# A change to a kernel

A Trainium2 kernel in Tile for eight cores. Each change is traced through the code before it is run; then its result is given, and at the end why.

## The inputs

From the reference program:

~~~python
kernel_name = 'mk_xattn_ffn_d2_seqx_r8_c8e7ea'
~~~

The reference program's inputs, by name, type and shape, before any split over the cores:

~~~text
x: bfloat16 [8, 128, 256]
ctx_2048: bfloat16 [8, 128, 256]
L0_xattn_ssm_kernel: bfloat16 [16, 256]
L0_xattn_D: bfloat16 [16]
L0_ffn_Wr: bfloat16 [256, 8]
L0_ffn_Wg: bfloat16 [8, 256, 256]
L0_ffn_Wu: bfloat16 [8, 256, 256]
L0_ffn_Wd: bfloat16 [8, 256, 256]
L1_xattn_theta_w: bfloat16 [64, 128]
L1_xattn_theta_b: bfloat16 [64]
L1_xattn_phi_w: bfloat16 [64, 128]
L1_xattn_phi_b: bfloat16 [64]
L1_xattn_g_w: bfloat16 [64, 128]
L1_xattn_g_b: bfloat16 [64]
L1_xattn_ln_gamma: bfloat16 [64, 256]
L1_xattn_ln_beta: bfloat16 [64, 256]
L1_xattn_out_w: bfloat16 [128, 64]
L1_xattn_out_b: bfloat16 [128]
L1_ffn_gate_w: bfloat16 [32, 256]
L1_ffn_w11: bfloat16 [32, 128, 256]
L1_ffn_w33: bfloat16 [32, 128, 256]
L1_ffn_w22: bfloat16 [32, 256, 128]
L1_ffn_sw1: bfloat16 [256, 256]
L1_ffn_sw2: bfloat16 [256, 256]
L1_ffn_sw3: bfloat16 [256, 256]
~~~

## The kernel

This version passes the check below.

~~~python
from concourse import mybir
import concourse.bass as bass
from concourse.kernels.custom_comms import mesh
A = mybir.ActivationFunctionType
O = mybir.AluOpType
X = mybir.AxisListType.X
BF = mybir.dt.bfloat16
HF = mybir.dt.float16
F32 = mybir.dt.float32
G = [list(range(8))]
S8 = ("core_a", "core_b", "hbm")
def input_shard_spec():
    r = {n: (S8, None, None) for n in ("x", "ctx_2048", "L1_ffn_w11", "L1_ffn_w33", "L1_ffn_w22")}
    for n in ("L1_ffn_sw1", "L1_ffn_sw3", "L1_ffn_sw2"):
        r[n] = (S8, None)
    return r
def kernel(tc, ins, outs):
    nc = tc.nc
    E = mybir.EngineType
    with tc.tile_pool(name="sb", bufs=1) as sb, tc.tile_pool(name="wk", bufs=2) as wk, tc.tile_pool(
        name="ps", bufs=2, space=bass.MemoryType.PSUM
    ) as ps, tc.tile_pool(name="acc", bufs=1, space=bass.MemoryType.PSUM) as accp, tc.tile_pool(
        name="dr", bufs=1, space=bass.MemoryType.DRAM
    ) as dr:
        wallA = sb.tile([128, 8, 4, 4, 128], BF, name="wallA")
        wallB = sb.tile([128, 8, 4, 256], BF, name="wallB")
        wallS = sb.tile([128, 8, 2, 96], BF, name="wallS")
        every = sb.tile([128, 8, 256], BF, name="every")
        with tc.collective(
            replica_groups=G, shared_outs=[wallA[:], wallB[:], wallS[:], every[:]], sems=5
        ) as co, tc.manual_schedule(engines={E.PE, E.Activation, E.Pool, E.DVE, E.SP}):
            body(tc, ins, outs, sb, wk, ps, accp, dr, wallA, wallB, wallS, every, co)
def body(tc, ins, outs, sb, wk, ps, accp, dr, wallA, wallB, wallS, every, co):
    nc = tc.nc
    V, S, P, T = nc.vector, nc.scalar, nc.gpsimd, nc.tensor
    ld = nc.sync.dma_start
    cnt = [0]
    def mtile(shape, dt, tag="m"):
        cnt[0] += 1
        return ps.tile(shape, dt, name=f"pm{cnt[0]}", tag=tag)
    def sbt(name, shape, dt):
        return sb.tile(shape, dt, name=name)
    ssm = ins["L0_xattn_ssm_kernel"]
    pad = dr.tile([16, 384], BF, name="pad")
    zr = sbt("zr", [16, 128], BF)
    V.memset(zr[:], 0.0)
    nc.scalar.dma_start(pad[:, 128:384], ssm[:, :])
    ctx = sbt("ctx", [128, 256], BF)
    ld(ctx[:], ins["ctx_2048"][0])
    ld(pad[:, 0:128], zr[:])
    x0 = sbt("x0", [128, 256], BF)
    ld(x0[:], ins["x"][0])
    raw = {}
    for n in ("w11", "w33", "w22"):
        raw[n] = sbt("raw" + n, [128, 4 * 256], BF)
    for n in ("w11", "w33"):
        ld(raw[n][:].rearrange("p (e d) -> p e d", e=4), ins["L1_ffn_" + n].rearrange("e i d -> i e d"))
    TT = sbt("TT", [128, 16, 256], BF)
    p_ap = pad[:, :]
    for k in range(4):
        src = bass.AP(p_ap.tensor, p_ap.offset + 1 + k * 4 * 384, [[1, 128], [384, 4], [1, 256]])
        ld(TT[:, k * 4 : k * 4 + 4, :], src)
    ld(
        raw["w22"][:].rearrange("p (e c i) -> p e c i", e=4, c=2),
        ins["L1_ffn_w22"].rearrange("e (c p) i -> p e c i", p=128),
    )
    shst = sbt("shst", [128, 256], BF)
    for k, n in enumerate(("sw1", "sw3", "sw2", "gate_w")):
        ld(shst[k * 32 : k * 32 + 32, :], ins["L1_ffn_" + n][:, :])
    thph = sbt("thph", [128, 128], BF)
    ld(thph[0:64, :], ins["L1_xattn_theta_w"][:, :])
    ld(thph[64:128, :], ins["L1_xattn_phi_w"][:, :])
    wr = sbt("wr", [128, 2, 8], BF)
    ld(wr[:], ins["L0_ffn_Wr"].rearrange("(c p) e -> p c e", p=128))
    Wg, Wu, Wd = (sbt(n, [128, 8, 2, 256], BF) for n in ("Wg", "Wu", "Wd"))
    for half in range(2):
        for t, n in ((Wg, "L0_ffn_Wg"), (Wu, "L0_ffn_Wu"), (Wd, "L0_ffn_Wd")):
            ld(t[:, half * 4 : half * 4 + 4], ins[n][half * 4 : half * 4 + 4].rearrange("e (c p) i -> p e c i", p=128))
    ident = sbt("ident", [128, 128], BF)
    P.memset(ident[:], 1.0)
    P.affine_select(ident[:], ident[:], pattern=[[-1, 128]], compare_op=O.is_equal, fill=0.0, base=0, channel_multiplier=1)
    Dc = sbt("Dc", [128, 1], BF)
    P.dma_start(Dc[:], ins["L0_xattn_D"][:].unsqueeze(1).to_broadcast([16, 8]))
    bd = sbt("bd", [128, 16, 8], BF)
    P.memset(bd[:], 1.0)
    P.affine_select(bd[:], bd[:], pattern=[[-8, 16], [0, 8]], compare_op=O.is_ge, fill=0.0, base=0, channel_multiplier=1)
    P.affine_select(bd[:], bd[:], pattern=[[8, 16], [0, 8]], compare_op=O.is_ge, fill=0.0, base=7, channel_multiplier=-1)
    mhalf = sbt("mhalf", [128, 1], F32)
    V.memset(mhalf[:], -0.5)
    ones64 = sbt("ones64", [64, 64], F32)
    V.memset(ones64[:], 1.0 / 64.0)
    dmy = sbt("dmy", [128, 4], F32)
    S.activation(dmy[:, 0:1], mhalf[:], A.Silu)
    identh = sbt("identh", [128, 128], HF)
    V.tensor_copy(identh[:], ident[:])
    ident256 = sbt("ident256", [128, 128], BF)
    V.tensor_scalar(ident256[:], ident[:], 256.0, None, op0=O.mult)
    ident16 = sbt("ident16", [128, 128], BF)
    V.tensor_scalar(ident16[:], ident[:], 16.0, None, op0=O.mult)
    def layernorm(src, dst, k, down=1.0):
        st = sbt(f"st{k}", [128, 6], F32)
        V.bn_stats(st[:], src)
        mv = sbt(f"mv{k}", [128, 2], F32)
        V.bn_aggr(mv[:], st[:])
        ve = sbt(f"ve{k}", [128, 1], F32)
        V.tensor_scalar(ve[:], mv[:, 1:2], 1e-5, down * down, op0=O.add, op1=O.mult)
        rs = sbt(f"rs{k}", [128, 1], F32)
        P.tensor_tensor(rs[:], ve[:], mhalf[:], op=O.pow)
        return lambda: V.tensor_scalar(dst, src, mv[:, 0:1], rs[:], op0=O.subtract, op1=O.mult)
    def transpose2(src, name, copy):
        pt = mtile([128, 2, 128], HF)
        for c in range(2):
            T.transpose(pt[:, c, :], src[:, c * 128 : (c + 1) * 128], identh[:])
        d = sbt(name, [128, 2, 128], HF)
        copy(d[:], pt[:])
        return d
    crev = sbt("crev", [128, 2, 128], BF)
    V.tensor_copy(crev[:, 0, :], ctx[:, 127::-1])
    V.tensor_copy(crev[:, 1, :], ctx[:, 255:127:-1])
    ctp = mtile([128, 2, 128], F32)
    for c in range(2):
        T.matmul(ctp[:, c, :], crev[:, c, :], ident[:], start=True, stop=True)
    ctxT = sbt("ctxT", [128, 2, 128], HF)
    S.mul(ctxT[:], ctp[:], 0.25)
    q = sbt("q", [128, 256], HF)
    lnq = layernorm(x0[:], q[:], 0, 16.0)
    kv = [sbt(f"kv{c}", [128, 16, 8, 8], HF) for c in range(2)]
    def mkkv(e, c, hf):
        cc = ctxT[:, c, hf * 64 : hf * 64 + 64].rearrange("p (h i) -> p h i", i=8)
        e.tensor_tensor(
            kv[c][:, hf * 8 : hf * 8 + 8],
            cc.unsqueeze(3).to_broadcast([128, 8, 8, 8]),
            cc.unsqueeze(2).to_broadcast([128, 8, 8, 8]),
            op=O.mult,
        )
    mkkv(V, 0, 0)
    lnq()
    mkkv(P, 1, 1)
    mkkv(V, 1, 0)
    mkkv(V, 0, 1)
    qT = transpose2(q, "qT", S.copy)
    ownA = sbt("ownA", [128, 4, 4, 128], BF)
    ownB = sbt("ownB", [128, 4, 256], BF)
    for hf in range(2):
        pt = mtile([128, 2, 4, 128], BF, tag="gu"[hf])
        for k in range(2):
            for w in range(2):
                for dc in range(2):
                    o = (hf * 2 + k) * 256 + dc * 128
                    T.transpose(pt[:, k, w * 2 + dc, :], raw[("w11", "w33")[w]][:, o : o + 128], ident[:])
        S.copy(ownA[:, hf * 2 : hf * 2 + 2], pt[:])
    wq = sbt("wq", [128, 256], HF)
    P.tensor_tensor(wq[:], ctx[:], q[:], op=O.mult)
    gwn = sbt("gwn", [64, 128], BF)
    P.dma_start(gwn[:], ins["L1_xattn_g_w"][:, :])
    outw = sbt("outw", [128, 64], BF)
    P.dma_start(outw[:], ins["L1_xattn_out_w"][:, :])
    sm = {}
    for n, r in (("theta_b", 64), ("out_b", 128), ("phi_b", 64), ("g_b", 64)):
        sm[n] = sbt(n, [r, 1], BF)
        P.dma_start(sm[n][:], ins["L1_xattn_" + n][:].unsqueeze(1))
    gamma, beta = sbt("gamma", [64, 256], BF), sbt("beta", [64, 256], BF)
    P.dma_start(gamma[:], ins["L1_xattn_ln_gamma"][:, :])
    P.dma_start(beta[:], ins["L1_xattn_ln_beta"][:, :])
    bdD = sbt("bdD", [128, 128], BF)
    V.tensor_scalar(bdD[:], bd[:].rearrange("p a b -> p (a b)"), Dc[:], None, op0=O.mult)
    dps = mtile([128, 256], F32)
    T.matmul(dps[:], bdD[:], wq[:], start=True, stop=True)
    dsb = sbt("dsb", [128, 256], HF)
    S.copy(dsb[:], dps[:])
    dt_ = sbt("dt_", [128, 256], HF)
    P.tensor_tensor(dt_[:], dsb[:], ctx[:], op=O.mult)
    x1p = accp.tile([128, 256], F32, name="x1p", tag="acc")
    T.matmul(x1p[:], ident[:], x0[:], start=True, stop=False, skip_group_check=True)
    prod = sbt("prod", [128, 2, 8, 16, 8], HF)
    for hf in range(2):
        for lc in range(2):
            yt = mtile([128, 8, 8, 8], F32, tag="g" if lc == 0 else "u")
            for h in range(8):
                hh = hf * 8 + h
                o = yt[:, h].rearrange("p i j -> p (i j)")
                r0 = kv[0][:, hh].rearrange("p i j -> p (i j)")
                r1 = kv[1][:, hh].rearrange("p i j -> p (i j)")
                if lc == 0:
                    T.matmul(o, TT[:, hh, 0:128], r0, start=True, stop=True)
                else:
                    T.matmul(o, TT[:, hh, 128:256], r0, start=True, stop=False)
                    T.matmul(o, TT[:, hh, 0:128], r1, start=False, stop=True)
            qv = qT[:, lc, hf * 64 : hf * 64 + 64].rearrange("p (h i) -> p h i", i=8)
            V.tensor_tensor(
                prod[:, lc, :, hf * 8 : hf * 8 + 8, :].rearrange("p i h j -> p h i j"),
                yt[:],
                qv.unsqueeze(3).to_broadcast([128, 8, 8, 8]),
                op=O.mult,
            )
    pt = mtile([128, 4, 256], BF, tag="g")
    for k in range(4):
        for c in range(2):
            o = k * 256 + c * 128
            T.transpose(pt[:, k, c * 128 : c * 128 + 128], raw["w22"][:, o : o + 128], ident[:])
    S.copy(ownB[:], pt[:])
    T.matmul(x1p[:], ident16[:], dt_[:], start=False, stop=False, skip_group_check=True)
    for lc in range(2):
        for i in range(8):
            T.matmul(
                x1p[:, lc * 128 : lc * 128 + 128],
                prod[:, lc, i].rearrange("p h j -> p (h j)"),
                ident256[:],
                start=False,
                stop=(i == 7),
                skip_group_check=True,
            )
    x1 = sbt("x1", [128, 256], F32)
    xn1 = sbt("xn1", [128, 256], HF)
    ln1 = layernorm(x1p[:], xn1[:], 1)
    S.copy(x1[:], x1p[:])
    ln1()
    def bcast(dst, src_, k, pat):
        co.remote_dma_broadcast_einops(dst, src_, remote_sem=co.sems[k], repeat=pat)
        co.wait_inc(co.sems[k], 16, acquire=[dst])
    for k in range(2):
        bcast(wallA[:, :, 2 * k : 2 * k + 2], ownA[:, 2 * k : 2 * k + 2], k, "R p k a f -> S p R k a f")
    bcast(wallB[:], ownB[:], 2, "R p a f -> S p R a f")
    xn1T = transpose2(xn1, "xn1T", V.tensor_copy)
    lp = mtile([128, 8], F32)
    for c in range(2):
        T.matmul(lp[:], xn1T[:, c, :], wr[:, c, :], start=(c == 0), stop=(c == 1))
    def up0(e2):
        gp = mtile([128, 2, 2, 128], F32, tag="g")
        up = mtile([128, 2, 2, 128], F32, tag="u")
        for W, pt in ((Wg, gp), (Wu, up)):
            for e in range(2):
                for c in range(2):
                    for hc in range(2):
                        T.matmul(
                            pt[:, c, e, :],
                            W[:, e2 * 2 + e, hc, c * 128 : c * 128 + 128],
                            xn1T[:, hc, :],
                            start=(hc == 0),
                            stop=(hc == 1),
                        )
        return gp, up
    lg = sbt("lg", [128, 8], F32)
    V.tensor_copy(lg[:], lp[:])
    m8 = sbt("m8", [128, 8], F32)
    V.max(m8[:], lg[:])
    nb = sbt("nb", [128, 1], F32)
    V.tensor_scalar(nb[:], m8[:, 0:1], m8[:, 1:2], -0.5, op0=O.add, op1=O.mult)
    th0 = sbt("th0", [128, 8], F32)
    S.activation(th0[:], lg[:], A.Tanh, bias=nb[:])
    sel = sbt("sel", [128, 8], F32)
    V.tensor_scalar(sel[:], lg[:], m8[:, 1:2], 0.5, op0=O.is_ge, op1=O.mult)
    c0 = sbt("c0", [128, 8], HF)
    V.scalar_tensor_tensor(c0[:], th0[:], 1.0, sel[:], op0=O.add, op1=O.mult)
    cb0 = sbt("cb0", [128, 8, 128], BF)
    y0 = accp.tile([128, 256], F32, name="y0", tag="acc2")
    fl = lambda t: t[:].rearrange("p c e t -> p c (e t)")
    def silu0(gp):
        sg = wk.tile([128, 2, 2, 128], BF, name="sg", tag="sg")
        S.activation(sg[:], gp[:], A.Silu)
        return sg
    def act0(e2, sg, up):
        cbv = cb0[:, e2 * 2 : e2 * 2 + 2, :].rearrange("p e t -> p (e t)").unsqueeze(1).to_broadcast([128, 2, 256])
        hu = wk.tile([128, 2, 2, 128], BF, name="hu", tag="hu")
        V.scalar_tensor_tensor(fl(hu), fl(sg), 7.0, cbv, op0=O.min, op1=O.mult)
        hc_ = wk.tile([128, 2, 2, 128], BF, name="hc_", tag="hc_")
        V.scalar_tensor_tensor(hc_[:], hu[:], -7.0, up[:], op0=O.max, op1=O.mult)
        return hc_
    def down0(e2, hc_):
        for e in range(2):
            for c in range(2):
                T.matmul(
                    y0[:],
                    hc_[:, c, e, :],
                    Wd[:, e2 * 2 + e, c, :],
                    start=(e2 == 0 and e == 0 and c == 0),
                    stop=(e2 == 3 and e == 1 and c == 1),
                )
    def cbc0(qd):
        cp = mtile([128, 4, 128], F32)
        for e in range(4):
            T.matmul(cp[:, e, :], c0[:, qd * 4 + e : qd * 4 + e + 1].to_broadcast([128, 128]), ident[:], start=True, stop=True)
        S.copy(cb0[:, qd * 4 : qd * 4 + 4, :], cp[:])
    p0 = up0(0)
    s0 = silu0(p0[0])
    p1 = up0(1)
    cbc0(0)
    s1 = silu0(p1[0])
    h0 = act0(0, s0, p0[1])
    p2 = up0(2)
    cbc0(1)
    h1 = act0(1, s1, p1[1])
    s2 = silu0(p2[0])
    p3 = up0(3)
    down0(0, h0)
    h2 = act0(2, s2, p2[1])
    s3 = silu0(p3[0])
    down0(1, h1)
    S.activation(dmy[:, 1:2], s3[:, 0, 0, 0:1], A.Exp)
    h3 = act0(3, s3, p3[1])
    smp = mtile([128, 576], BF)
    T.transpose(smp[:, 0:128], thph[:], ident[:])
    T.transpose(smp[:, 128:192], gwn[:], ident[:64, :64])
    for dc in range(2):
        T.transpose(smp[:, 192 + dc * 128 : 320 + dc * 128], shst[:, dc * 128 : dc * 128 + 128], ident[:])
    T.transpose(smp[:64, 448:576], outw[:], ident[:])
    smT = sbt("smT", [128, 192], BF)
    S.copy(smT[:], smp[:, 0:192])
    thp = mtile([64, 256], F32)
    T.matmul(thp[:], smT[:, 0:64], ctx[:], start=True, stop=True)
    down0(2, h2)
    ownS = sbt("ownS", [128, 2, 96], BF)
    gaT = sbt("gaT", [128, 2, 32], BF)
    shv = smp[:, 192:448].rearrange("p (a f) -> p a f", a=2)
    S.copy(ownS[:], shv[:, :, 0:96])
    S.copy(gaT[:], shv[:, :, 96:128])
    outwT = sbt("outwT", [64, 128], BF)
    S.copy(outwT[:], smp[:64, 448:576])
    theta = sbt("theta", [64, 256], HF)
    S.activation(theta[:], thp[:], A.Identity, bias=sm["theta_b"][:])
    ctxb = sbt("ctxb", [128, 256], F32)
    P.tensor_scalar(ctxb[:], ctx[:], sm["out_b"][:], None, op0=O.add)
    bcast(wallS[:], ownS[:], 3, "R p a f -> S p R a f")
    down0(3, h3)
    x2 = sbt("x2", [128, 256], F32)
    V.tensor_tensor(x2[:], y0[:], x1[:], op=O.add)
    xn2 = sb.tile([128, 256], HF, name="xn2")
    layernorm(x2[:], xn2[:], 2)()
    x2c = sb.tile([128, 256], F32, name="x2c")
    P.tensor_tensor(x2c[:], x2[:], ctxb[:], op=O.add)
    php = mtile([64, 256], F32)
    T.matmul(php[:], smT[:, 64:128], xn2[:], start=True, stop=True)
    phi = sb.tile([64, 256], HF, name="phi")
    V.tensor_scalar(phi[:], php[:], sm["phi_b"][:], None, op0=O.add)
    gxp = mtile([128, 2, 64], F32)
    for c in range(2):
        T.matmul(gxp[:, c, :], xn2[:, c * 128 : c * 128 + 128], smT[:, 128:192], start=True, stop=True)
    gx = sb.tile([128, 2, 64], HF, name="gx")
    S.copy(gx[:], gxp[:])
    scp = mtile([128, 2, 256], F32, tag="g")
    for c in range(2):
        T.matmul(scp[:, c, :], theta[:, c * 128 : c * 128 + 128], phi[:], start=True, stop=True)
    nmx = sb.tile([128, 2], F32, name="nmx")
    V.tensor_reduce(nmx[:], scp[:], axis=X, op=O.max, negate=True)
    pe = sb.tile([128, 2, 256], BF, name="pe")
    sme = sb.tile([128, 2], F32, name="sme")
    for c in range(2):
        S.activation(pe[:, c, :], scp[:, c, :], A.Exp, bias=nmx[:, c : c + 1], accum_out=sme[:, c : c + 1])
    S.activation(dmy[:, 2:3], sme[:, 1:2], A.Silu)
    rsm = sb.tile([128, 2], F32, name="rsm")
    V.reciprocal(rsm[:], sme[:])
    dg = sb.tile([128, 2, 128], BF, name="dg")
    for c in range(2):
        V.tensor_scalar(dg[:, c, :], ident[:], rsm[:, c : c + 1], None, op0=O.mult)
    ptp = mtile([128, 2, 256], F32, tag="u")
    pT = sb.tile([128, 2, 256], BF, name="pT")
    for sc in range(2):
        for c in range(2):
            T.matmul(ptp[:, sc, c * 128 : c * 128 + 128], pe[:, c, sc * 128 : sc * 128 + 128], dg[:, c, :], start=True, stop=True)
        (S.copy if sc == 0 else V.tensor_copy)(pT[:, sc, :], ptp[:, sc, :])
    txp = mtile([64, 256], F32)
    for sc in range(2):
        T.matmul(txp[:], gx[:, sc, :], pT[:, sc, :], start=(sc == 0), stop=(sc == 1))
    st = sb.tile([64, 6], F32, name="lst")
    V.bn_stats(st[:], txp[:])
    mv = sb.tile([64, 2], F32, name="lmv")
    V.bn_aggr(mv[:], st[:])
    sq = sb.tile([64, 2], F32, name="lsq")
    V.tensor_scalar(sq[:, 0:1], mv[:, 0:1], sm["g_b"][:], None, op0=O.add)
    V.scalar_tensor_tensor(sq[:, 1:2], sq[:, 0:1], sq[:, 0:1], mv[:, 1:2], op0=O.mult, op1=O.add)
    mmp = mtile([64, 2], F32)
    T.matmul(mmp[:], ones64[:], sq[:], start=True, stop=True)
    mm = sb.tile([64, 2], F32, name="mm")
    V.tensor_copy(mm[:], mmp[:])
    m2 = sb.tile([64, 1], F32, name="m2")
    V.scalar_tensor_tensor(m2[:], mm[:, 0:1], mm[:, 0:1], mm[:, 1:2], op0=O.mult, op1=O.subtract)
    vv = sb.tile([64, 1], F32, name="vv")
    V.tensor_scalar(vv[:], m2[:], -1.0, 1e-5, op0=O.mult, op1=O.add)
    lrs = sb.tile([64, 1], F32, name="lrs")
    P.tensor_tensor(lrs[:], vv[:], mhalf[:64, :], op=O.pow)
    gbm = sb.tile([64, 1], F32, name="gbm")
    V.tensor_scalar(gbm[:], mm[:, 0:1], -1.0, sm["g_b"][:], op0=O.mult, op1=O.add)
    z = sb.tile([64, 256], F32, name="z")
    V.scalar_tensor_tensor(z[:], txp[:], gbm[:], gamma[:], op0=O.add, op1=O.mult)
    z2 = sb.tile([64, 256], F32, name="z2")
    V.scalar_tensor_tensor(z2[:], z[:], lrs[:], beta[:], op0=O.mult, op1=O.add)
    hr = sb.tile([64, 256], BF, name="hr")
    V.tensor_scalar(hr[:], z2[:], 0.0, None, op0=O.max)
    wtp = mtile([128, 256], F32)
    T.matmul(wtp[:], outwT[:], hr[:], start=True, stop=True)
    x3 = sb.tile([128, 256], F32, name="x3")
    V.tensor_tensor(x3[:], wtp[:], x2c[:], op=O.add)
    xn3 = sb.tile([128, 256], HF, name="xn3")
    layernorm(x3[:], xn3[:], 3)()
    xn3T = transpose2(xn3, "xn3T", V.tensor_copy)
    gtp = mtile([128, 32], F32)
    for c in range(2):
        T.matmul(gtp[:], xn3T[:, c, :], gaT[:, c, :], start=(c == 0), stop=(c == 1))
    lg1 = sb.tile([128, 32], F32, name="lg1")
    V.tensor_copy(lg1[:], gtp[:])
    th1 = sb.tile([128, 32], F32, name="th1")
    S.activation(th1[:], lg1[:], A.Tanh, scale=0.5)
    sig = sb.tile([128, 32], F32, name="sig")
    V.tensor_scalar(sig[:], th1[:], 0.5, 0.5, op0=O.mult, op1=O.add)
    gm = sb.tile([128, 8], F32, name="gm")
    V.tensor_reduce(gm[:], lg1[:].rearrange("p (g k) -> p g k", k=4), axis=X, op=O.max)
    gs = sb.tile([128, 8], F32, name="gs")
    V.max(gs[:], gm[:])
    pen = sb.tile([128, 8], F32, name="pen")
    V.tensor_scalar(pen[:], gm[:], gs[:, 3:4], -1e30, op0=O.is_lt, op1=O.mult)
    ml = sb.tile([128, 32], F32, name="ml")
    V.tensor_tensor(
        ml[:].rearrange("p (g k) -> p g k", k=4),
        lg1[:].rearrange("p (g k) -> p g k", k=4),
        pen[:].unsqueeze(2).to_broadcast([128, 8, 4]),
        op=O.add,
    )
    t8 = sb.tile([128, 8], F32, name="t8")
    V.max(t8[:], ml[:])
    ws = sb.tile([128, 32], F32, name="ws")
    wsum = sb.tile([128, 1], F32, name="wsum")
    V.scalar_tensor_tensor(ws[:], ml[:], t8[:, 5:6], sig[:], op0=O.is_ge, op1=O.mult, accum_out=wsum[:])
    rw = sb.tile([128, 1], F32, name="rw")
    V.reciprocal(rw[:], wsum[:])
    c1 = sb.tile([128, 32], HF, name="c1")
    V.tensor_scalar(c1[:], ws[:], rw[:], 2.5, op0=O.mult, op1=O.mult)
    y1 = accp.tile([128, 256], F32, name="y1", tag="acc")
    hsh = sbt("hsh", [128, 2, 128], BF)
    hh = []
    def up1(gi):
        k, r0 = gi // 2, (gi % 2) * 4
        gp = mtile([128, 4, 128], F32, tag="g")
        up = mtile([128, 4, 128], F32, tag="u")
        for wi, pt in ((0, gp), (2, up)):
            for e in range(4):
                for dc in range(2):
                    T.matmul(pt[:, e, :], wallA[:, r0 + e, k, wi + dc, :], xn3T[:, dc, :], start=(dc == 0), stop=(dc == 1))
        return gp, up
    def cbc1(gi):
        k, r0 = gi // 2, (gi % 2) * 4
        cp = mtile([128, 4, 128], F32)
        for e in range(4):
            ce = (r0 + e) * 4 + k
            T.matmul(cp[:, e, :], c1[:, ce : ce + 1].to_broadcast([128, 128]), ident[:], start=True, stop=True)
        cb = wk.tile([128, 4, 128], BF, name="cb", tag="cb")
        S.copy(cb[:], cp[:])
        return cb
    def act1(gi, gp, up, cb):
        sg = wk.tile([128, 4, 128], BF, name="sg4", tag="sg4")
        S.activation(sg[:], gp[:], A.Silu)
        hu = wk.tile([128, 4, 128], BF, name="hu4", tag="hu4")
        V.tensor_tensor(hu[:], sg[:], up[:], op=O.mult)
        hc_ = sbt(f"hc4_{gi}", [128, 4, 128], BF)
        V.tensor_tensor(hc_[:], hu[:], cb[:], op=O.mult)
        hh.append(hc_)
    def down1(gi):
        k, r0 = gi // 2, (gi % 2) * 4
        for e in range(4):
            T.matmul(y1[:], hh[gi][:, e, :], wallB[:, r0 + e, k, :], start=(gi == 0 and e == 0), stop=False)
    s13 = sbt("s13", [128, 2, 2, 256], BF)
    for wi in range(2):
        P.tensor_copy(
            s13[:, wi].rearrange("p a (r f) -> p r a f", f=32), wallS[:, :, :, wi * 32 : wi * 32 + 32]
        )
    pp = up1(0)
    for gi in range(8):
        cb = cbc1(gi)
        nx = up1(gi + 1) if gi < 7 else None
        act1(gi, *pp, cb)
        pp = nx
        if gi >= 4:
            down1(gi - 4)
    gp = mtile([128, 4, 128], F32, tag="g")
    up = mtile([128, 4, 128], F32, tag="u")
    for wi, pt in ((0, gp), (1, up)):
        for e in range(2):
            for dc in range(2):
                T.matmul(
                    pt[:, e, :],
                    s13[:, wi, dc, e * 128 : e * 128 + 128],
                    xn3T[:, dc, :],
                    start=(dc == 0),
                    stop=(dc == 1),
                )
    sgs = sbt("sgs", [128, 2, 128], BF)
    S.activation(sgs[:], gp[:, 0:2, :], A.Silu)
    V.tensor_tensor(hsh[:], sgs[:], up[:, 0:2, :], op=O.mult)
    for gi in range(4, 8):
        down1(gi)
    for c in range(2):
        T.matmul(y1[:], hsh[:, c, :], wallS[:, :, c, 64:96], start=False, stop=(c == 1))
    x4 = sbt("x4", [128, 256], BF)
    V.tensor_tensor(x4[:], y1[:], x3[:], op=O.add)
    bcast(every[:], x4[:], 4, "R p f -> S p R f")
    ld(outs[0].rearrange("b p l -> p b l"), every[:])
~~~

## The check

Each version is built for the chip and then run in the instruction-level simulator with its race detector on. The run must end, and the outputs must be finite and agree with the reference within bounds. A version can fail by a data race, a semaphore race, a deadlock, NaN or inf, wrong values, a read of memory that it has not written, or a refusal by the build. The simulator fills memory that was never written with NaN and refuses most reads of bytes that still belong to an earlier tile. Tile gives a tile its slot at its first write; tiles of one tag take their slots in the order in which the code first writes them, while other ready work may be reordered; a deadlock over slots is found when the kernel is built.

## Change 1, to the kernel above

~~~diff
--- before.py
+++ after.py
@@ -27,7 +27,7 @@
         wallS = sb.tile([128, 8, 2, 96], BF, name="wallS")
         every = sb.tile([128, 8, 256], BF, name="every")
         with tc.collective(
-            replica_groups=G, shared_outs=[wallA[:], wallB[:], wallS[:], every[:]], sems=5
+            replica_groups=G, shared_outs=[wallA[:], wallB[:], wallS[:], every[:]], sems=6
         ) as co, tc.manual_schedule(engines={E.PE, E.Activation, E.Pool, E.DVE, E.SP}):
             body(tc, ins, outs, sb, wk, ps, accp, dr, wallA, wallB, wallS, every, co)
 def body(tc, ins, outs, sb, wk, ps, accp, dr, wallA, wallB, wallS, every, co):
@@ -60,6 +60,12 @@
     for k in range(4):
         src = bass.AP(p_ap.tensor, p_ap.offset + 1 + k * 4 * 384, [[1, 128], [384, 4], [1, 256]])
         ld(TT[:, k * 4 : k * 4 + 4, :], src)
+    wr = sbt("wr", [128, 2, 8], BF)
+    ld(wr[:], ins["L0_ffn_Wr"].rearrange("(c p) e -> p c e", p=128))
+    Wg, Wu, Wd = (sbt(n, [128, 8, 2, 256], BF) for n in ("Wg", "Wu", "Wd"))
+    for half in range(2):
+        for t, n in ((Wg, "L0_ffn_Wg"), (Wu, "L0_ffn_Wu"), (Wd, "L0_ffn_Wd")):
+            ld(t[:, half * 4 : half * 4 + 4], ins[n][half * 4 : half * 4 + 4].rearrange("e (c p) i -> p e c i", p=128))
     ld(
         raw["w22"][:].rearrange("p (e c i) -> p e c i", e=4, c=2),
         ins["L1_ffn_w22"].rearrange("e (c p) i -> p e c i", p=128),
@@ -70,12 +76,6 @@
     thph = sbt("thph", [128, 128], BF)
     ld(thph[0:64, :], ins["L1_xattn_theta_w"][:, :])
     ld(thph[64:128, :], ins["L1_xattn_phi_w"][:, :])
-    wr = sbt("wr", [128, 2, 8], BF)
-    ld(wr[:], ins["L0_ffn_Wr"].rearrange("(c p) e -> p c e", p=128))
-    Wg, Wu, Wd = (sbt(n, [128, 8, 2, 256], BF) for n in ("Wg", "Wu", "Wd"))
-    for half in range(2):
-        for t, n in ((Wg, "L0_ffn_Wg"), (Wu, "L0_ffn_Wu"), (Wd, "L0_ffn_Wd")):
-            ld(t[:, half * 4 : half * 4 + 4], ins[n][half * 4 : half * 4 + 4].rearrange("e (c p) i -> p e c i", p=128))
     ident = sbt("ident", [128, 128], BF)
     P.memset(ident[:], 1.0)
     P.affine_select(ident[:], ident[:], pattern=[[-1, 128]], compare_op=O.is_equal, fill=0.0, base=0, channel_multiplier=1)
@@ -87,6 +87,13 @@
     P.affine_select(bd[:], bd[:], pattern=[[8, 16], [0, 8]], compare_op=O.is_ge, fill=0.0, base=7, channel_multiplier=-1)
     mhalf = sbt("mhalf", [128, 1], F32)
     V.memset(mhalf[:], -0.5)
+    fz = sbt("fz", [128, 512], BF)
+    V.memset(fz[:], 0.5)
+    onesr = sbt("onesr", [128, 256], BF)
+    V.memset(onesr[:], 1.0)
+    def warm(t, n):
+        for _ in range(n):
+            T.matmul(t[:], fz[:, 0:128], fz[:], start=True, stop=True, skip_group_check=True)
     ones64 = sbt("ones64", [64, 64], F32)
     V.memset(ones64[:], 1.0 / 64.0)
     dmy = sbt("dmy", [128, 4], F32)
@@ -95,18 +102,32 @@
     V.tensor_copy(identh[:], ident[:])
     ident256 = sbt("ident256", [128, 128], BF)
     V.tensor_scalar(ident256[:], ident[:], 256.0, None, op0=O.mult)
+    identF = sbt("identF", [128, 128], F32)
+    V.tensor_copy(identF[:], ident[:])
     ident16 = sbt("ident16", [128, 128], BF)
     V.tensor_scalar(ident16[:], ident[:], 16.0, None, op0=O.mult)
-    def layernorm(src, dst, k, down=1.0):
+    def lnstats(src, k):
         st = sbt(f"st{k}", [128, 6], F32)
         V.bn_stats(st[:], src)
         mv = sbt(f"mv{k}", [128, 2], F32)
         V.bn_aggr(mv[:], st[:])
-        ve = sbt(f"ve{k}", [128, 1], F32)
-        V.tensor_scalar(ve[:], mv[:, 1:2], 1e-5, down * down, op0=O.add, op1=O.mult)
         rs = sbt(f"rs{k}", [128, 1], F32)
-        P.tensor_tensor(rs[:], ve[:], mhalf[:], op=O.pow)
-        return lambda: V.tensor_scalar(dst, src, mv[:, 0:1], rs[:], op0=O.subtract, op1=O.mult)
+        V.tensor_scalar(mv[:, 1:2], mv[:, 1:2], 1e-5, None, op0=O.add)
+        P.tensor_tensor(rs[:], mv[:, 1:2], mhalf[:], op=O.pow)
+        return mv, rs
+    def center(src, mv, k):
+        xc = sbt(f"xc{k}", [128, 256], HF)
+        V.tensor_scalar(xc[:], src, mv[:, 0:1], None, op0=O.subtract)
+        return xc
+    def normT(xc, rs, k):
+        dgr = sbt(f"dgr{k}", [128, 128], HF)
+        V.tensor_scalar(dgr[:], identh[:], rs[:], None, op0=O.mult)
+        pt = mtile([128, 2, 128], F32)
+        d = sbt(f"xnT{k}", [128, 2, 128], HF)
+        for c in range(2):
+            T.matmul(pt[:, c, :], xc[:, c * 128 : (c + 1) * 128], dgr[:], start=True, stop=True)
+            (V.tensor_copy if c == 0 else S.copy)(d[:, c, :], pt[:, c, :])
+        return d
     def transpose2(src, name, copy):
         pt = mtile([128, 2, 128], HF)
         for c in range(2):
@@ -123,7 +144,8 @@
     ctxT = sbt("ctxT", [128, 2, 128], HF)
     S.mul(ctxT[:], ctp[:], 0.25)
     q = sbt("q", [128, 256], HF)
-    lnq = layernorm(x0[:], q[:], 0, 16.0)
+    mv0, rs0 = lnstats(x0[:], 0)
+    rq = sbt("rq", [128, 1], F32)
     kv = [sbt(f"kv{c}", [128, 16, 8, 8], HF) for c in range(2)]
     def mkkv(e, c, hf):
         cc = ctxT[:, c, hf * 64 : hf * 64 + 64].rearrange("p (h i) -> p h i", i=8)
@@ -134,7 +156,8 @@
             op=O.mult,
         )
     mkkv(V, 0, 0)
-    lnq()
+    V.tensor_scalar(rq[:], rs0[:], 1.0 / 16.0, None, op0=O.mult)
+    V.tensor_scalar(q[:], x0[:], mv0[:, 0:1], rq[:], op0=O.subtract, op1=O.mult)
     mkkv(P, 1, 1)
     mkkv(V, 1, 0)
     mkkv(V, 0, 1)
@@ -156,9 +179,12 @@
     outw = sbt("outw", [128, 64], BF)
     P.dma_start(outw[:], ins["L1_xattn_out_w"][:, :])
     sm = {}
-    for n, r in (("theta_b", 64), ("out_b", 128), ("phi_b", 64), ("g_b", 64)):
+    for n, r in (("theta_b", 64), ("phi_b", 64)):
         sm[n] = sbt(n, [r, 1], BF)
         P.dma_start(sm[n][:], ins["L1_xattn_" + n][:].unsqueeze(1))
+    outbr, gbr = sbt("outbr", [1, 128], BF), sbt("gbr", [1, 64], BF)
+    P.dma_start(outbr[:], ins["L1_xattn_out_b"][:].unsqueeze(0))
+    P.dma_start(gbr[:], ins["L1_xattn_g_b"][:].unsqueeze(0))
     gamma, beta = sbt("gamma", [64, 256], BF), sbt("beta", [64, 256], BF)
     P.dma_start(gamma[:], ins["L1_xattn_ln_gamma"][:, :])
     P.dma_start(beta[:], ins["L1_xattn_ln_beta"][:, :])
@@ -193,12 +219,6 @@
                 qv.unsqueeze(3).to_broadcast([128, 8, 8, 8]),
                 op=O.mult,
             )
-    pt = mtile([128, 4, 256], BF, tag="g")
-    for k in range(4):
-        for c in range(2):
-            o = k * 256 + c * 128
-            T.transpose(pt[:, k, c * 128 : c * 128 + 128], raw["w22"][:, o : o + 128], ident[:])
-    S.copy(ownB[:], pt[:])
     T.matmul(x1p[:], ident16[:], dt_[:], start=False, stop=False, skip_group_check=True)
     for lc in range(2):
         for i in range(8):
@@ -211,17 +231,16 @@
                 skip_group_check=True,
             )
     x1 = sbt("x1", [128, 256], F32)
-    xn1 = sbt("xn1", [128, 256], HF)
-    ln1 = layernorm(x1p[:], xn1[:], 1)
+    mv1, rs1 = lnstats(x1p[:], 1)
+    xc1 = center(x1p[:], mv1, 1)
     S.copy(x1[:], x1p[:])
-    ln1()
+    xn1T = normT(xc1, rs1, 1)
     def bcast(dst, src_, k, pat):
         co.remote_dma_broadcast_einops(dst, src_, remote_sem=co.sems[k], repeat=pat)
         co.wait_inc(co.sems[k], 16, acquire=[dst])
-    for k in range(2):
+    def bcastA(k):
         bcast(wallA[:, :, 2 * k : 2 * k + 2], ownA[:, 2 * k : 2 * k + 2], k, "R p k a f -> S p R k a f")
-    bcast(wallB[:], ownB[:], 2, "R p a f -> S p R a f")
-    xn1T = transpose2(xn1, "xn1T", V.tensor_copy)
+    bcastA(0)
     lp = mtile([128, 8], F32)
     for c in range(2):
         T.matmul(lp[:], xn1T[:, c, :], wr[:, c, :], start=(c == 0), stop=(c == 1))
@@ -273,7 +292,7 @@
                     y0[:],
                     hc_[:, c, e, :],
                     Wd[:, e2 * 2 + e, c, :],
-                    start=(e2 == 0 and e == 0 and c == 0),
+                    start=False,
                     stop=(e2 == 3 and e == 1 and c == 1),
                 )
     def cbc0(qd):
@@ -282,150 +301,174 @@
             T.matmul(cp[:, e, :], c0[:, qd * 4 + e : qd * 4 + e + 1].to_broadcast([128, 128]), ident[:], start=True, stop=True)
         S.copy(cb0[:, qd * 4 : qd * 4 + 4, :], cp[:])
     p0 = up0(0)
+    T.matmul(y0[:], identF[:], x1[:], start=True, stop=False)
     s0 = silu0(p0[0])
+    cbc0(0)
     p1 = up0(1)
-    cbc0(0)
+    h0 = act0(0, s0, p0[1])
     s1 = silu0(p1[0])
-    h0 = act0(0, s0, p0[1])
+    cbc0(1)
     p2 = up0(2)
-    cbc0(1)
     h1 = act0(1, s1, p1[1])
     s2 = silu0(p2[0])
-    p3 = up0(3)
     down0(0, h0)
-    h2 = act0(2, s2, p2[1])
-    s3 = silu0(p3[0])
-    down0(1, h1)
-    S.activation(dmy[:, 1:2], s3[:, 0, 0, 0:1], A.Exp)
-    h3 = act0(3, s3, p3[1])
     smp = mtile([128, 576], BF)
     T.transpose(smp[:, 0:128], thph[:], ident[:])
     T.transpose(smp[:, 128:192], gwn[:], ident[:64, :64])
     for dc in range(2):
         T.transpose(smp[:, 192 + dc * 128 : 320 + dc * 128], shst[:, dc * 128 : dc * 128 + 128], ident[:])
     T.transpose(smp[:64, 448:576], outw[:], ident[:])
-    smT = sbt("smT", [128, 192], BF)
-    S.copy(smT[:], smp[:, 0:192])
-    thp = mtile([64, 256], F32)
-    T.matmul(thp[:], smT[:, 0:64], ctx[:], start=True, stop=True)
-    down0(2, h2)
+    p3 = up0(3)
+    h2 = act0(2, s2, p2[1])
     ownS = sbt("ownS", [128, 2, 96], BF)
     gaT = sbt("gaT", [128, 2, 32], BF)
     shv = smp[:, 192:448].rearrange("p (a f) -> p a f", a=2)
     S.copy(ownS[:], shv[:, :, 0:96])
-    S.copy(gaT[:], shv[:, :, 96:128])
+    bcast(wallS[:], ownS[:], 3, "R p a f -> S p R a f")
+    bcastA(1)
+    s3 = silu0(p3[0])
+    S.activation(dmy[:, 1:2], s3[:, 0, 0, 0:1], A.Exp)
+    down0(1, h1)
+    pt = mtile([128, 4, 256], BF, tag="g")
+    for k in range(4):
+        for c in range(2):
+            o = k * 256 + c * 128
+            T.transpose(pt[:, k, c * 128 : c * 128 + 128], raw["w22"][:, o : o + 128], ident[:])
+    h3 = act0(3, s3, p3[1])
+    smT = sbt("smT", [128, 192], BF)
+    S.copy(smT[:], smp[:, 0:192])
     outwT = sbt("outwT", [64, 128], BF)
     S.copy(outwT[:], smp[:64, 448:576])
+    down0(2, h2)
+    thp = mtile([64, 256], F32)
+    T.matmul(thp[:], smT[:, 0:64], ctx[:], start=True, stop=True)
     theta = sbt("theta", [64, 256], HF)
     S.activation(theta[:], thp[:], A.Identity, bias=sm["theta_b"][:])
-    ctxb = sbt("ctxb", [128, 256], F32)
-    P.tensor_scalar(ctxb[:], ctx[:], sm["out_b"][:], None, op0=O.add)
-    bcast(wallS[:], ownS[:], 3, "R p a f -> S p R a f")
+    S.copy(gaT[:], shv[:, :, 96:128])
+    S.copy(ownB[:], pt[:])
+    bcast(wallB[:], ownB[:], 2, "R p a f -> S p R a f")
+    x3p = accp.tile([128, 256], F32, name="x3p", tag="acc")
+    T.matmul(x3p[:], ident[:], ctx[:], start=True, stop=False)
+    T.matmul(x3p[:], outbr[:], onesr[0:1, :], start=False, stop=False)
     down0(3, h3)
+    mv2, rs2 = lnstats(y0[:], 2)
+    xc2 = center(y0[:], mv2, 2)
     x2 = sbt("x2", [128, 256], F32)
-    V.tensor_tensor(x2[:], y0[:], x1[:], op=O.add)
-    xn2 = sb.tile([128, 256], HF, name="xn2")
-    layernorm(x2[:], xn2[:], 2)()
-    x2c = sb.tile([128, 256], F32, name="x2c")
-    P.tensor_tensor(x2c[:], x2[:], ctxb[:], op=O.add)
+    S.copy(x2[:], y0[:])
+    pgT = sbt("pgT", [128, 128], HF)
+    V.tensor_scalar(pgT[:], smT[:, 64:192], rs2[:], None, op0=O.mult)
     php = mtile([64, 256], F32)
-    T.matmul(php[:], smT[:, 64:128], xn2[:], start=True, stop=True)
-    phi = sb.tile([64, 256], HF, name="phi")
+    T.matmul(php[:], pgT[:, 0:64], xc2[:], start=True, stop=True)
+    phi = sbt("phi", [64, 256], HF)
     V.tensor_scalar(phi[:], php[:], sm["phi_b"][:], None, op0=O.add)
     gxp = mtile([128, 2, 64], F32)
     for c in range(2):
-        T.matmul(gxp[:, c, :], xn2[:, c * 128 : c * 128 + 128], smT[:, 128:192], start=True, stop=True)
-    gx = sb.tile([128, 2, 64], HF, name="gx")
+        T.matmul(gxp[:, c, :], xc2[:, c * 128 : c * 128 + 128], pgT[:, 64:128], start=True, stop=False)
+        T.matmul(gxp[:, c, :], onesr[0:1, 0:128], gbr[:], start=False, stop=True)
+    gx = sbt("gx", [128, 2, 64], HF)
     S.copy(gx[:], gxp[:])
     scp = mtile([128, 2, 256], F32, tag="g")
     for c in range(2):
         T.matmul(scp[:, c, :], theta[:, c * 128 : c * 128 + 128], phi[:], start=True, stop=True)
-    nmx = sb.tile([128, 2], F32, name="nmx")
+    stp = mtile([128, 2, 256], F32, tag="u")
+    for sc in range(2):
+        T.matmul(stp[:, sc, :], phi[:, sc * 128 : sc * 128 + 128], theta[:], start=(sc == 0), stop=False, skip_group_check=True)
+    T.matmul(x3p[:], identF[:], x2[:], start=False, stop=False)
+    nmx = sbt("nmx", [128, 2], BF)
     V.tensor_reduce(nmx[:], scp[:], axis=X, op=O.max, negate=True)
-    pe = sb.tile([128, 2, 256], BF, name="pe")
-    sme = sb.tile([128, 2], F32, name="sme")
-    for c in range(2):
-        S.activation(pe[:, c, :], scp[:, c, :], A.Exp, bias=nmx[:, c : c + 1], accum_out=sme[:, c : c + 1])
-    S.activation(dmy[:, 2:3], sme[:, 1:2], A.Silu)
-    rsm = sb.tile([128, 2], F32, name="rsm")
-    V.reciprocal(rsm[:], sme[:])
-    dg = sb.tile([128, 2, 128], BF, name="dg")
-    for c in range(2):
-        V.tensor_scalar(dg[:, c, :], ident[:], rsm[:, c : c + 1], None, op0=O.mult)
-    ptp = mtile([128, 2, 256], F32, tag="u")
-    pT = sb.tile([128, 2, 256], BF, name="pT")
+    pT = sbt("pT", [128, 2, 256], BF)
     for sc in range(2):
         for c in range(2):
-            T.matmul(ptp[:, sc, c * 128 : c * 128 + 128], pe[:, c, sc * 128 : sc * 128 + 128], dg[:, c, :], start=True, stop=True)
-        (S.copy if sc == 0 else V.tensor_copy)(pT[:, sc, :], ptp[:, sc, :])
-    txp = mtile([64, 256], F32)
+            T.matmul(
+                stp[:, sc, c * 128 : c * 128 + 128],
+                nmx[:, c : c + 1].to_broadcast([128, 128]),
+                ident[:],
+                start=False,
+                stop=True,
+                skip_group_check=True,
+            )
+        S.activation(pT[:, sc, :], stp[:, sc, :], A.Exp)
+    S.activation(dmy[:, 2:3], pT[:, 1, 0:1], A.Silu)
+    txp = mtile([64, 2, 256], F32)
     for sc in range(2):
-        T.matmul(txp[:], gx[:, sc, :], pT[:, sc, :], start=(sc == 0), stop=(sc == 1))
-    st = sb.tile([64, 6], F32, name="lst")
-    V.bn_stats(st[:], txp[:])
-    mv = sb.tile([64, 2], F32, name="lmv")
-    V.bn_aggr(mv[:], st[:])
-    sq = sb.tile([64, 2], F32, name="lsq")
-    V.tensor_scalar(sq[:, 0:1], mv[:, 0:1], sm["g_b"][:], None, op0=O.add)
-    V.scalar_tensor_tensor(sq[:, 1:2], sq[:, 0:1], sq[:, 0:1], mv[:, 1:2], op0=O.mult, op1=O.add)
+        T.matmul(txp[:, 0, :], onesr[:, 0:64], pT[:, sc, :], start=(sc == 0), stop=(sc == 1), skip_group_check=True)
+        T.matmul(txp[:, 1, :], gx[:, sc, :], pT[:, sc, :], start=False, stop=(sc == 1), skip_group_check=True)
+    rsm = sbt("rsm", [64, 256], F32)
+    V.reciprocal(rsm[:], txp[:, 0, :])
+    tx = sbt("tx", [64, 256], F32)
+    V.tensor_tensor(tx[:], txp[:, 1, :], rsm[:], op=O.mult)
+    st = sbt("lst", [64, 6], F32)
+    V.bn_stats(st[:], tx[:])
+    sq = sbt("sq", [64, 2], F32)
+    V.bn_aggr(sq[:], st[:])
+    V.scalar_tensor_tensor(sq[:, 1:2], sq[:, 0:1], sq[:, 0:1], sq[:, 1:2], op0=O.mult, op1=O.add)
     mmp = mtile([64, 2], F32)
     T.matmul(mmp[:], ones64[:], sq[:], start=True, stop=True)
-    mm = sb.tile([64, 2], F32, name="mm")
-    V.tensor_copy(mm[:], mmp[:])
-    m2 = sb.tile([64, 1], F32, name="m2")
-    V.scalar_tensor_tensor(m2[:], mm[:, 0:1], mm[:, 0:1], mm[:, 1:2], op0=O.mult, op1=O.subtract)
-    vv = sb.tile([64, 1], F32, name="vv")
-    V.tensor_scalar(vv[:], m2[:], -1.0, 1e-5, op0=O.mult, op1=O.add)
-    lrs = sb.tile([64, 1], F32, name="lrs")
+    ngm = sbt("ngm", [64, 1], F32)
+    V.tensor_scalar(ngm[:], mmp[:, 0:1], -1.0, None, op0=O.mult)
+    vv = sbt("vv", [64, 1], F32)
+    e2 = sbt("e2", [64, 1], F32)
+    V.tensor_scalar(e2[:], mmp[:, 1:2], 1e-5, None, op0=O.add)
+    V.scalar_tensor_tensor(vv[:], mmp[:, 0:1], ngm[:], e2[:], op0=O.mult, op1=O.add)
+    lrs = sbt("lrs", [64, 1], F32)
     P.tensor_tensor(lrs[:], vv[:], mhalf[:64, :], op=O.pow)
-    gbm = sb.tile([64, 1], F32, name="gbm")
-    V.tensor_scalar(gbm[:], mm[:, 0:1], -1.0, sm["g_b"][:], op0=O.mult, op1=O.add)
-    z = sb.tile([64, 256], F32, name="z")
-    V.scalar_tensor_tensor(z[:], txp[:], gbm[:], gamma[:], op0=O.add, op1=O.mult)
-    z2 = sb.tile([64, 256], F32, name="z2")
+    z = sbt("z", [64, 256], F32)
+    V.scalar_tensor_tensor(z[:], tx[:], ngm[:], gamma[:], op0=O.add, op1=O.mult)
+    z2 = sbt("z2", [64, 256], F32)
     V.scalar_tensor_tensor(z2[:], z[:], lrs[:], beta[:], op0=O.mult, op1=O.add)
-    hr = sb.tile([64, 256], BF, name="hr")
+    hr = sbt("hr", [64, 256], BF)
     V.tensor_scalar(hr[:], z2[:], 0.0, None, op0=O.max)
-    wtp = mtile([128, 256], F32)
-    T.matmul(wtp[:], outwT[:], hr[:], start=True, stop=True)
-    x3 = sb.tile([128, 256], F32, name="x3")
-    V.tensor_tensor(x3[:], wtp[:], x2c[:], op=O.add)
-    xn3 = sb.tile([128, 256], HF, name="xn3")
-    layernorm(x3[:], xn3[:], 3)()
-    xn3T = transpose2(xn3, "xn3T", V.tensor_copy)
+    T.matmul(x3p[:], outwT[:], hr[:], start=False, stop=True)
+    mv3, rs3 = lnstats(x3p[:], 3)
+    xc3 = center(x3p[:], mv3, 3)
+    x3 = sbt("x3", [128, 256], F32)
+    S.copy(x3[:], x3p[:])
+    s13 = sbt("s13", [128, 2, 2, 256], BF)
+    for wi in range(2):
+        P.tensor_copy(
+            s13[:, wi].rearrange("p a (r f) -> p r a f", f=32), wallS[:, :, :, wi * 32 : wi * 32 + 32]
+        )
+    xn3T = normT(xc3, rs3, 3)
     gtp = mtile([128, 32], F32)
     for c in range(2):
         T.matmul(gtp[:], xn3T[:, c, :], gaT[:, c, :], start=(c == 0), stop=(c == 1))
-    lg1 = sb.tile([128, 32], F32, name="lg1")
-    V.tensor_copy(lg1[:], gtp[:])
-    th1 = sb.tile([128, 32], F32, name="th1")
-    S.activation(th1[:], lg1[:], A.Tanh, scale=0.5)
-    sig = sb.tile([128, 32], F32, name="sig")
+    gp = mtile([128, 4, 128], F32, tag="g")
+    up = mtile([128, 4, 128], F32, tag="u")
+    for wi, pt in ((0, gp), (1, up)):
+        for e in range(2):
+            for dc in range(2):
+                T.matmul(
+                    pt[:, e, :], s13[:, wi, dc, e * 128 : e * 128 + 128], xn3T[:, dc, :], start=(dc == 0), stop=(dc == 1)
+                )
+    th1 = sbt("th1", [128, 32], F32)
+    S.activation(th1[:], gtp[:], A.Tanh, scale=0.5)
+    gm = sbt("gm", [128, 8], F32)
+    gv = gtp[:].rearrange("p (g k) -> p g k", k=4)
+    V.tensor_reduce(gm[:], gv, axis=X, op=O.max)
+    gs = sbt("gs", [128, 8], F32)
+    V.max(gs[:], gm[:])
+    sig = sbt("sig", [128, 32], F32)
     V.tensor_scalar(sig[:], th1[:], 0.5, 0.5, op0=O.mult, op1=O.add)
-    gm = sb.tile([128, 8], F32, name="gm")
-    V.tensor_reduce(gm[:], lg1[:].rearrange("p (g k) -> p g k", k=4), axis=X, op=O.max)
-    gs = sb.tile([128, 8], F32, name="gs")
-    V.max(gs[:], gm[:])
-    pen = sb.tile([128, 8], F32, name="pen")
+    pen = sbt("pen", [128, 8], F32)
     V.tensor_scalar(pen[:], gm[:], gs[:, 3:4], -1e30, op0=O.is_lt, op1=O.mult)
-    ml = sb.tile([128, 32], F32, name="ml")
+    ml = sbt("ml", [128, 32], F32)
     V.tensor_tensor(
-        ml[:].rearrange("p (g k) -> p g k", k=4),
-        lg1[:].rearrange("p (g k) -> p g k", k=4),
-        pen[:].unsqueeze(2).to_broadcast([128, 8, 4]),
-        op=O.add,
+        ml[:].rearrange("p (g k) -> p g k", k=4), gv, pen[:].unsqueeze(2).to_broadcast([128, 8, 4]), op=O.add
     )
-    t8 = sb.tile([128, 8], F32, name="t8")
+    sgs = sbt("sgs", [128, 2, 128], BF)
+    S.activation(sgs[:], gp[:, 0:2, :], A.Silu)
+    t8 = sbt("t8", [128, 8], F32)
     V.max(t8[:], ml[:])
-    ws = sb.tile([128, 32], F32, name="ws")
-    wsum = sb.tile([128, 1], F32, name="wsum")
+    ws = sbt("ws", [128, 32], F32)
+    wsum = sbt("wsum", [128, 1], F32)
     V.scalar_tensor_tensor(ws[:], ml[:], t8[:, 5:6], sig[:], op0=O.is_ge, op1=O.mult, accum_out=wsum[:])
-    rw = sb.tile([128, 1], F32, name="rw")
+    rw = sbt("rw", [128, 1], F32)
     V.reciprocal(rw[:], wsum[:])
-    c1 = sb.tile([128, 32], HF, name="c1")
+    c1 = sbt("c1", [128, 32], HF)
     V.tensor_scalar(c1[:], ws[:], rw[:], 2.5, op0=O.mult, op1=O.mult)
+    hsh = sbt("hsh", [128, 2, 128], BF)
+    V.tensor_tensor(hsh[:], sgs[:], up[:, 0:2, :], op=O.mult)
     y1 = accp.tile([128, 256], F32, name="y1", tag="acc")
-    hsh = sbt("hsh", [128, 2, 128], BF)
     hh = []
     def up1(gi):
         k, r0 = gi // 2, (gi % 2) * 4
@@ -443,53 +486,46 @@
             ce = (r0 + e) * 4 + k
             T.matmul(cp[:, e, :], c1[:, ce : ce + 1].to_broadcast([128, 128]), ident[:], start=True, stop=True)
         cb = wk.tile([128, 4, 128], BF, name="cb", tag="cb")
-        S.copy(cb[:], cp[:])
-        return cb
-    def act1(gi, gp, up, cb):
+        return cb, cp
+    def silu1(gp):
         sg = wk.tile([128, 4, 128], BF, name="sg4", tag="sg4")
         S.activation(sg[:], gp[:], A.Silu)
+        return sg
+    def mul1(gi, sg, up):
         hu = wk.tile([128, 4, 128], BF, name="hu4", tag="hu4")
         V.tensor_tensor(hu[:], sg[:], up[:], op=O.mult)
+        return hu
+    def cmul1(gi, hu, cb):
         hc_ = sbt(f"hc4_{gi}", [128, 4, 128], BF)
         V.tensor_tensor(hc_[:], hu[:], cb[:], op=O.mult)
         hh.append(hc_)
     def down1(gi):
         k, r0 = gi // 2, (gi % 2) * 4
         for e in range(4):
-            T.matmul(y1[:], hh[gi][:, e, :], wallB[:, r0 + e, k, :], start=(gi == 0 and e == 0), stop=False)
-    s13 = sbt("s13", [128, 2, 2, 256], BF)
-    for wi in range(2):
-        P.tensor_copy(
-            s13[:, wi].rearrange("p a (r f) -> p r a f", f=32), wallS[:, :, :, wi * 32 : wi * 32 + 32]
-        )
+            T.matmul(y1[:], hh[gi][:, e, :], wallB[:, r0 + e, k, :], start=False, stop=(gi == 7 and e == 3))
     pp = up1(0)
+    sgc = silu1(pp[0])
+    T.matmul(y1[:], identF[:], x3[:], start=True, stop=False)
     for gi in range(8):
-        cb = cbc1(gi)
         nx = up1(gi + 1) if gi < 7 else None
-        act1(gi, *pp, cb)
+        cb, cp = cbc1(gi)
+        hu = mul1(gi, sgc, pp[1])
+        S.copy(cb[:], cp[:])
+        if nx:
+            sgc = silu1(nx[0])
+        cmul1(gi, hu, cb)
         pp = nx
-        if gi >= 4:
-            down1(gi - 4)
-    gp = mtile([128, 4, 128], F32, tag="g")
-    up = mtile([128, 4, 128], F32, tag="u")
-    for wi, pt in ((0, gp), (1, up)):
-        for e in range(2):
-            for dc in range(2):
-                T.matmul(
-                    pt[:, e, :],
-                    s13[:, wi, dc, e * 128 : e * 128 + 128],
-                    xn3T[:, dc, :],
-                    start=(dc == 0),
-                    stop=(dc == 1),
-                )
-    sgs = sbt("sgs", [128, 2, 128], BF)
-    S.activation(sgs[:], gp[:, 0:2, :], A.Silu)
-    V.tensor_tensor(hsh[:], sgs[:], up[:, 0:2, :], op=O.mult)
-    for gi in range(4, 8):
+        if gi >= 3:
+            down1(gi - 3)
+    for c in range(2):
+        T.matmul(y1[:], hsh[:, c, :], wallS[:, :, c, 64:96], start=False, stop=False)
+    for gi in range(5, 8):
         down1(gi)
-    for c in range(2):
-        T.matmul(y1[:], hsh[:, c, :], wallS[:, :, c, 64:96], start=False, stop=(c == 1))
     x4 = sbt("x4", [128, 256], BF)
-    V.tensor_tensor(x4[:], y1[:], x3[:], op=O.add)
-    bcast(every[:], x4[:], 4, "R p f -> S p R f")
-    ld(outs[0].rearrange("b p l -> p b l"), every[:])
+    for h in range(2):
+        V.tensor_copy(x4[h * 64 : h * 64 + 64, :], y1[h * 64 : h * 64 + 64, :])
+    for h in range(2):
+        bcast(every[h * 64 : h * 64 + 64], x4[h * 64 : h * 64 + 64, :], 4 + h, "R p f -> S p R f")
+    ov = outs[0].rearrange("b p l -> p b l")
+    for h in range(2):
+        ld(ov[h * 64 : h * 64 + 64], every[h * 64 : h * 64 + 64])
~~~

### Trace

1. The hunks in order.
 - `sems=6`; six indices are used, 0 to 5.
 - Loads of `wr`, `Wg`, `Wu`, `Wd` move ahead of the `w22` load.
 - New `fz`, `onesr`, `identF`, and `warm`, which is never called.
 - `layernorm` becomes `lnstats`, `center`, `normT`; q uses `rq`.
 - `out_b` and `g_b` become the rows `outbr`, `gbr`.
 - `w22` transposes and the B, S, A1 broadcasts move.
 - `y0` is seeded by `identF` @ `x1`; `x3p` (tag acc) and `y1` gather their residuals in PSUM.
 - Attention computes transposed scores in `stp` (tag u), and its sums in `txp[64,2,256]`.
 - The shared expert moves ahead of the routed loop, which is re-pipelined.
 - The output goes in two 64-partition halves on sems 4 and 5.

2. Moved loads and new constants. The first read of `wr` and `Wg` is after `xn1T`, far below. `identF` is copied from `ident` after its affine_select. `onesr` is memset before `outbr` uses it. `outbr` is [1,128] and `gbr` [1,64], each DMA-written once. No use of `sm["out_b"]` or `sm["g_b"]` survives: `ctxb`, the old `sq` line and `gbm` are all removed. Closed.

3. LN of q. The old rs was ((var+eps)*256)^-0.5 = std^-1/16. The new `rq` is `rs0 * 1.0/16.0`. Same value. The in-place add on `mv[:, 1:2]` precedes the Pool pow, and later readers take only column 0. Tile orders V to Pool to V.

4. `normT`. out[m,n] = sum_k xc[k, m] * dgr[k, n] = xc[n,m]*rs[n], the transposed normalised tile. Both operands are fp16. Does the second `start=True` in the bank damage half 0? The Trainium skill's PSUM page says only bits are cleared, not data, and group 0 has stopped. V reads half 0 while T would write half 1 of one bank; Tile serializes same-bank pairs of two engines, so there is no collision. Unscaled `xc` in fp16 must stay below 65504: it is the fp32 `x1p` less its mean, whose size rests on inputs not printed in numbers. Nothing shown suggests such a size.

5. `y0`. `T.matmul(y0[:], identF[:], x1[:], start=True, stop=False)` is fp32 with fp32; `x1` is written by `S.copy` beforehand. All sixteen `down0` matmuls have `start=False`, the last `stop=True`. y0 = x1 + FFN, so `x2` as a plain copy equals the old sum. `lnstats(y0)` follows `down0(3, h3)`.

6. Tag m, two slots, from `xn1T` on: normT pt, lp, cp(0), cp(1), smp, thp, php, gxp, txp, mmp, normT pt, gtp, cp0, cp1 and on. cp(0) needs pt's two copies, issued earlier. thp needs cp(1) copied: `cbc0(1)` is earlier. php needs thp (`theta`) and gxp needs smp's last read, `S.copy(gaT[:], ...)`; both precede it. txp needs php (`phi`), mmp needs gxp (`gx`), pt needs `tx`, gtp needs mmp (`ngm`, `e2`, `vv`). cp1 needs gtp, read last by `ml`, before the loop. No cycle.

7. Tags g and u. p2 takes p0's slots: `s0`, `h0` precede it. p3 takes p1's: `s1`, `h1` precede. The w22 `pt` takes p2's g: `s2` precedes. `scp` takes p3's g: `s3` precedes. `stp` takes p2's u: `h2` precedes. The shared gp takes the w22 slot, after `S.copy(ownB...)`; shared up takes p3's u, after `h3`. up1(0) takes scp and stp, read by the reduce and the Exps. up1(1), in trip 0, needs shared gp and up: `sgs` and `hsh` come before. up1(2), in trip 1, needs pair 0: `silu1` and `mul1(0)` are issued before. up1(7), in trip 6, needs pair 5, freed in trips 4 and 5. Closed.

8. Pool wk. `hc_` has two buffers: h2 needs h0 consumed, and `down0(0, h0)` precedes act0(2); h3 needs h1, and `down0(1, h1)` precedes act0(3). cb0[0:4] comes from cbc0(0) before h0 and h1; cbc0(1) is before h2. `sg4`, `hu4` and `cb` each have their readers issued before their second reuse.

9. Tag acc, one buffer: x1p, x3p, y1. x3p is first written after x1p's three readers (stats, center, `S.copy`). y1's first write follows `S.copy(x3[:], x3p[:])`, also the matmul's input. x3p = ctx + out_b[m]*1 + x2 + outwT.T@hr, equal to the old wtp + x2c; the last has `stop=True`.

10. Transposed scores. `stp[:, sc, :]` = phi_sc.T @ theta. sc=0 starts and clears the whole bank's bits; sc=1 with `start=False` finds clear bits and overwrites, as the PSUM page states. The nmx matmul gives out[m,n] = nmx[n,c] and adds where bits are set: each of four [128,128] blocks gets its query's negative maximum. Rounding `nmx` to bf16 shifts a whole column and cancels in the division. Exp sc=0 reads the bank before T writes sc=1's shift; Tile orders this pair.

11. `nmx` is BF where it was F32, output of `V.tensor_reduce(..., op=O.max, negate=True)`. Could the build's low-precision check refuse it? A maximum accumulates no rounding error, and the output is in SBUF, so the PSUM 4-byte rule does not bite. The Trainium skill does not say how that check treats max. The question stays open.

12. `txp`. Plane 0 starts and clears the bank; plane 1 at sc=0 overwrites, and at sc=1 both add. Width 2*256*4 = 2048 bytes, one bank. Plane 0 is the column sum on 64 rows; `gx` carries g_b through `onesr[0:1, 0:128]` x `gbr`, so after division g_b is whole. `tx` reads one PSUM input. In gxp, c=0 is stopped before c=1 starts.

13. Statistics. sq1 = mean²+var; mmp averages over 64; vv = mmp0*(-m) + (E2+eps). z = (tx-m)*gamma. The old formula with g_b folded in is the same. The vv instruction has one PSUM tensor, a pointer scalar and an SBUF in1. `pgT` scales smT columns 64:192 by rs2 per row, the contraction row, so php and gxp match the old xn2 products.

14. Router and experts. `gv` and `th1` read gtp directly; each V instruction has at most one PSUM tensor. y1 starts with `identF` @ `x3`; down1 runs 0..4 in trips 3..7, then 5, 6, 7, all eight; `hh[gi-3]` exists each time. hsh precedes 5..7, and `stop=(gi == 7 and e == 3)` is last. x4 is the copy of y1.

15. Broadcasts. Order is now sems 0, 3, 1, 2, 4, 5; each has one send and one wait of 16, the same on every core. ownS, ownB and ownA are written before their sends. None of these sends depends on an instruction after its own wait. The halves touch disjoint partitions 0-63 and 64-127 of `every`, each with its own semaphore, so no increment of one satisfies the other. `ld(ov[...])` follows the acquire of its half. Whether a 64-partition send still totals 16 lies inside the collective helper, which is not printed; the count of 16 serves differently shaped sends here.

16. Weighing. Arithmetic, slots, bits and semaphores all close. The riskiest new access is `stp` sc=1 written with `start=False`; it closes on `start=(sc == 0)` clearing the whole bank first. What remains open is the bf16 output of the max reduction and the helper's handling of 64 partitions; neither shows a fault in the printed lines. The forecast is a pass.

Verdict before the run: it passes the check (chance of passing: 75 in 100).

### Result

The version passed the check.

## Why change 1 passed

A near version produced NaN or inf:

~~~text
concourse.bass_interp.WorkerFailure: Worker process crashed during simulation: 3 (exit code 1), 6 (exit code 1)
Worker 3 raised bass_rust.NonfiniteError: rsm_584 has 128 nonfinite elements, 0.78125%
(The other workers' errors are in this exception's `raised`, and on stderr.)
~~~

From that version to this one:

~~~diff
--- before.py
+++ after.py
@@ -373,5 +373,5 @@
     stp = mtile([128, 2, 256], F32, tag="u")
     for sc in range(2):
-        T.matmul(stp[:, sc, :], phi[:, sc * 128 : sc * 128 + 128], theta[:], start=True, stop=False, skip_group_check=True)
+        T.matmul(stp[:, sc, :], phi[:, sc * 128 : sc * 128 + 128], theta[:], start=(sc == 0), stop=False, skip_group_check=True)
     T.matmul(x3p[:], identF[:], x2[:], start=False, stop=False)
     nmx = sbt("nmx", [128, 2], BF)
@@ -393,5 +393,5 @@
     for sc in range(2):
         T.matmul(txp[:, 0, :], onesr[:, 0:64], pT[:, sc, :], start=(sc == 0), stop=(sc == 1), skip_group_check=True)
-        T.matmul(txp[:, 1, :], gx[:, sc, :], pT[:, sc, :], start=(sc == 0), stop=(sc == 1), skip_group_check=True)
+        T.matmul(txp[:, 1, :], gx[:, sc, :], pT[:, sc, :], start=False, stop=(sc == 1), skip_group_check=True)
     rsm = sbt("rsm", [64, 256], F32)
     V.reciprocal(rsm[:], txp[:, 0, :])
~~~

The change is easiest to break where two accumulation groups share one PSUM bank: `stp` [128, 2, 256] in F32 fills one 2 KiB bank, and so does `txp`. The deciding rule is on the Trainium skill's PSUM page: a first matmul with the start flag clears the written-bits of the whole bank on its quadrants, not only of its own columns.

In `stp`, `start=(sc == 0)` lets only the first half clear. The second half finds clear bits and overwrites, and both halves keep their bits, so the later `nmx` matmuls, `start=False`, add to the scores.

In the near version `start=True` at sc=1 cleared the first half's bits. The sc=0 `nmx` matmuls then overwrote the scores with the negated maximum alone, and `A.Exp` saw no score to balance it. In `txp`, plane 1's `start=(sc == 0)` cleared plane 0's bits, so the sum at sc=1 replaced the sum at sc=0.

The message names `rsm`, the reciprocal of plane 0. Of 64 × 256 values 0.78125% is 128, or two columns of 64 rows. In the near version plane 0 kept the sc=1 sum alone, so the message points to the `txp` line: the `stp` fault spoilt only the sc=0 weights, which that sum had lost. Where a column's largest score lies in the sc=0 half and its 128 weights at sc=1 all underflow, the remaining sum is zero and its reciprocal is not finite; the sums themselves are not printed. The two `start` lines are the only difference, and with both mended the run passes; no run shown mends only one.

On a chip. No chip run of this version is shown, and a pass in the simulator leaves that open.

The trace in hindsight. The forecast was right. Steps 10 and 12 decided it: they close the shared-bank groups of `stp` and `txp` on the whole-bank clear, exactly the lines in which the near version differs. The pass settles step 11's doubt about the bf16 `nmx`: the build accepts that max reduction. It also settles, in the simulator only, step 15's doubt over the 64-partition sends, which rested on a helper not printed, and step 4's guess that unscaled `xc` stays within fp16 for these inputs. Step 15's separate semaphores hold by `4 + h`.

To carry over. When two accumulation groups are open at once in the same PSUM bank and quadrant, check that only the first matmul issued there carries the start flag, and that any later matmul meant to add finds its columns' written-bits still set.
